# A change to a kernel

A Trainium2 kernel in raw Bass. Each change is traced through the code before it is run; then its result is given, and at the end why.

## The inputs

From the reference program:

~~~python
kernel_name = 'mk_seq_preln_d1_jaxref_r8_e7e0e7'
~~~

The reference program's inputs, by name, type and shape:

~~~text
L0_attn_x: float32 [8, 512, 128]
L0_attn_Wq: float32 [128, 1024]
L0_attn_bq: float32 [1024]
L0_attn_Wkv: float32 [128, 2048]
L0_attn_bkv: float32 [2048]
L0_attn_Wo: float32 [1024, 128]
L0_attn_bo: float32 [128]
L0_ffn_w1s: float32 [128, 512]
L0_ffn_w2s: float32 [128, 512]
L0_ffn_w3s: float32 [512, 128]
L0_ffn_W1: float32 [8, 128, 512]
L0_ffn_W2: float32 [8, 128, 512]
L0_ffn_W3: float32 [8, 512, 128]
L0_ffn_Wg: float32 [128, 8]
~~~

## The kernel

This version passes the check below. Parts that the changes do not touch are left out, as marked.

~~~python
from contextlib import ExitStack
import concourse.bass as bass
from concourse import mybir
F32 = mybir.dt.float32
F32R = mybir.dt.float32r
BF16 = mybir.dt.bfloat16
F16 = mybir.dt.float16
U32 = mybir.dt.uint32
I32 = mybir.dt.int32
ALU = mybir.AluOpType
ACT = mybir.ActivationFunctionType
AX_X = mybir.AxisListType.X
P = 128
BATCH, SEQ, EMB = 8, 512, 128
HEADS, DHEAD = 16, 64
HALF = DHEAD // 2
GROUP = P // HALF
GROUPS = HEADS // GROUP
QT = SEQ // P
UNITS = [[(0, 0), (1, 0), (1, 1)], [(2, k) for k in range(3)], [(3, k) for k in range(4)]]
NU = len(UNITS)
STEPS = GROUP * NU
BSTEPS = GROUPS * STEPS
GW = GROUP * DHEAD
TILES = BATCH * QT
EPS = 1e-5
EXPERTS, INTER = 8, 512
TOKENS = BATCH * SEQ
ROW = EMB + 1
NOBODY = TOKENS
RTILES = TILES + EXPERTS - 1
SLOTS = RTILES * P
CHUNK = INTER // P
RING = 8
AHEAD = 2
# ... lines 36 to 41 stand in the diff
def chunks_of(hg, last=False):
    kinds = [OT0, OT1, WO]
    kinds += [] if last and hg == GROUPS - 1 else [QB, V01, V23]
    kinds += [] if last and hg >= GROUPS - 2 else [KA, KB, QA]
    kinds += {1: [BACK, LN2] if last else [BACK, LN2, LNT], 2: [LG]}.get(hg, [])
    return sorted(kinds, key=lambda k: (SLOT_OF[k], -k))
def chunks_before(hg, kind, last=False):
    return sum(len(chunks_of(i, last)) for i in range(hg)) + chunks_of(hg, last).index(kind)
CHUNKS_PER_BATCH = sum(len(chunks_of(i)) for i in range(GROUPS))
assert CHUNKS_PER_BATCH % 2 == 0
def chunk_at(b, hg, kind, last=False):
    n = chunks_before(hg, kind, last)
    return FIRST_CHUNKS + CHUNKS_PER_BATCH * b + n, (FIRST_CHUNKS + n) % 2
def first_chunk(m):
# ... lines 56 to 59 left out
def attention(nc, ctx, x, wqk, wv, wo, bqk, bv, bo, tables, x_res, xn2, logits, xt2_all, zeros_to, consts):
    def sb(name, shape, dt):
        return ctx.enter_context(nc.sbuf_tensor(name, shape, dt))
    def sem(name):
        return ctx.enter_context(nc.semaphore(name))
    NG = GROUPS
    wqk_hi = sb("wqk_hi", [P, NG, 4, P], F16)
    wqk_lo = sb("wqk_lo", [P, NG, 4, P], F16)
    wv_hi = sb("wv_hi", [P, NG, GW], F16)
    wv_lo = sb("wv_lo", [P, NG, GW], F16)
    wo_hi = sb("wo_hi", [P, 2 * NG, EMB], F16)
    wo_lo = sb("wo_lo", [P, 2 * NG, EMB], F16)
    wo_raw = xn2[:, :, :].rearrange("p t r -> p (t r)")[:, 0:2 * NG * EMB].rearrange("p (g m) -> p g m", m=EMB)
    rope = sb("rope", [P, 2, 2, 2, SEQ], F32)
    bqk_s = sb("bqk_s", [P, NG, 4], F32)
# ... lines 75 to 81 left out
    acc = sb("acc", [P, SEQ], F32)
# ... lines 83 to 85 left out
    mhalf = sb("mhalf", [P, QT], F32)
    wait_pad = sb("wait_pad", [P, 1], F32)
    rstd = sb("rstd", [P, QT], F32)
    xn = sb("xn", [P, QT, EMB], F32)
    stats2 = sb("stats2", [P, QT, 6], F32)
    mv2 = sb("mv2", [P, QT, 2], F32)
    veps2 = sb("veps2", [P, QT], F32)
    rstd2 = sb("rstd2", [P, QT], F32)
    xn2_t = sb("xn2_t", [P, QT, EMB], F32)
    xt2 = sb("xt2", [P, SEQ], F32)
    wg_s = sb("wg_s", [P, EXPERTS], F32)
    xt_hi = sb("xt_hi", [P, 2, SEQ], F16)
    xt_lo = sb("xt_lo", [P, 2, SEQ], F16)
    k_half = sb("k_half", [P, 2, SEQ], F32)
# ... lines 100 to 115 stand in the diff
    w_down, wo_down = (down[:, i:i + 1].bitcast(F32) for i in range(2))
    w_pieces = ((wqk_hi, wqk_lo, 0, 1), (wv_hi, wv_lo, 0, 1), (wqk_hi, wqk_lo, 1, 2), (wqk_hi, wqk_lo, 2, NG), (wv_hi, wv_lo, 1, NG))
    def w_piece(k):
        hi, lo, g0, g1 = w_pieces[k]
        first, wide = (0, 4 * P) if hi is wqk_hi else (NG * 4 * P, GW)
        flat = (lambda t: t[:, g0:g1, :, :].rearrange("p g k m -> p (g k m)")) if hi is wqk_hi else (
            lambda t: t[:, g0:g1, :].rearrange("p g m -> p (g m)"))
        return flat(hi), flat(lo), w_raw[:, first + g0 * wide:first + g1 * wide]
# ... lines 124 to 129 stand in the diff
    o_sb = sb("o_sb", [P, QT, GW], F32)
    ot_hi = sb("ot_hi", [P, 2, QT, P], F16)
    ot_lo = sb("ot_lo", [P, 2, QT, P], F16)
    with ExitStack() as pctx:
        ps_s = pctx.enter_context(nc.psum_tensor("ps_s", [P, 2, 512], F32))
        ps_pt = pctx.enter_context(nc.psum_tensor("ps_pt", [P, 2, 512], F32))
        ps_o = pctx.enter_context(nc.psum_tensor("ps_o", [P, 2, 2, GW], F32))
        ps_m = pctx.enter_context(nc.psum_tensor("ps_m", [P, 2, 512], F32))
        in_qkv = sem("in_qkv")
        in_rope = sem("in_rope")
        in_w = sem("in_w")
        in_next = sem("in_next")
        in_x0 = sem("in_x0")
        in_x = sem("in_x")
# ... lines 144 to 146 left out
        wsplit = sem("wsplit")
# ... lines 148 to 160 left out
        kbd = sem("kbd")
        kmul = sem("kmul")
        qmul = sem("qmul")
        qad = sem("qad")
        qam = sem("qam")
        radd = sem("radd")
        rhi = sem("rhi")
        rlo = sem("rlo")
        stacked = [sem(f"stacked{h}") for h in range(GROUP)]
        wsum = sem("wsum")
        wnorm = sem("wnorm")
        scaling = sem("scaling")
        scaled = sem("scaled")
        wosum = sem("wosum")
# ... lines 175 to 185 stand in the diff
        ptlo = sem("ptlo")
        pvd = sem("pvd")
        zeroed = sem("zeroed")
        rec = sem("rec")
        normed = sem("normed")
        otd = sem("otd")
        otl = sem("otl")
        woh = sem("woh")
        wol = sem("wol")
        added = sem("added")
        resd = sem("resd")
        block = pctx.enter_context(nc.Block())
        def tiles_of(u):
            blocks = UNITS[u]
# ... lines 200 to 205 left out
        def _(sp):
            xr = x.rearrange("b (t p) e -> p (b t) e", p=P)
            sp.dma_start(x_res[:, QT:2 * QT, :], xr[:, 0:QT, :]).then_inc(in_x0, 16)
            sp.dma_start(w_raw[:, 0:4 * NG * P], wqk).then_inc(in_qkv, 16)
            sp.dma_start(w_raw[:, 4 * NG * P:4 * NG * P + NG * GW], wv).then_inc(in_qkv, 16)
            sp.dma_start(ident[:, :], tables["ident"]).then_inc(in_qkv, 16)
            sp.dma_start(bqk_s[:, :, :], bqk).then_inc(in_qkv, 16)
            sp.dma_start(rope[:, :, :, :, :], tables["rope"]).then_inc(in_rope, 16)
            for dst, src in ((wo_raw.rearrange("p g m -> p (g m)"), wo), (bv_s[:, :], bv),
                             (bo_s[:, :], bo.rearrange("(e o) -> e o", o=1)), (ident_b[:, :], tables["ident_b"]),
                             (causal[:, :], tables["causal"]), (wg_s[:, :], tables["wg"])):
                sp.dma_start(dst, src).then_inc(in_w, 16)
            next_consts = [name for name in consts if name != "ident"]
            for name in next_consts:
                sp.dma_start(consts[name][:, :], tables[name]).then_inc(in_next, 16)
            sp.dma_start(x_res[:, 2 * QT:, :], xr[:, QT:, :]).then_inc(in_x, 16)
            def stack_head(G, h):
                used = STEPS * (G - 1) + NU * (h + 1)
                if not isinstance(G, int):
                    used = sp.snap(used)
                if h == 0:
                    sp.wait_ge(rlo, 2 * G + 2)
# ... lines 228 to 237 stand in the diff
            def save_xn2(b):
                dst = xn2[:, bass.ds(b * QT, QT), 0:EMB] if isinstance(b, int) else xn2_slot(b)
                x_off = b * (P * SEQ) if isinstance(b, int) else sp.snap(b * (P * SEQ))
                sp.wait_ge(ln2, 13 * b + 13)
                sp.dma_start(dst, xn2_t[:, :, :]).then_inc(xn2_saved, 16)
                x_dst = bass.AP(tensor=xt2_all.tensor, offset=x_off, ap=[[SEQ, P], [1, SEQ]])
                sp.wait_ge(xt2d, b + 1)
                sp.dma_start(x_dst, xt2[:, :]).then_inc(xt2_saved, 16)
            def xn2_slot(b):
                full = xn2[:, 0:QT, 0:EMB]
                return bass.AP(tensor=full.tensor, offset=sp.snap(b * (QT * ROW)), ap=[list(a) for a in full.ap])
            def batch(b, last):
                for hg in range(NG - 1 if last else NG):
                    for h in range(GROUP):
# ... lines 252 to 256 left out
            for h in range(GROUP):
# ... lines 258 to 267 left out
        def _(pool):
            nc.gpsimd.memset(mhalf[:, :], -0.5).then_inc(const, 1)
            nc.gpsimd.memset(ones_f[:, :], 1.0).then_inc(const, 1)
# ... lines 271 to 277 left out
            def rstd_of(b):
                if 0 < b:
                    pool.wait_ge(ln, 13 * b + 8)
                    nc.gpsimd.tensor_scalar(veps[:, :], mv[:, :, 1], EPS, X_UP ** -2, ALU.add, ALU.mult).then_inc(ln, 1)
                pool.wait_ge(ln, 13 * b + 9)
                nc.gpsimd.tensor_tensor(rstd[:, :], veps[:, :], mhalf[:, :], ALU.pow).then_inc(ln_rstd, 1)
            def rstd2_of(b):
                if b < BATCH:
                    pool.wait_ge(ln2, 13 * b + 8)
                    nc.gpsimd.tensor_scalar(veps2[:, :], mv2[:, :, 1], EPS, 1.0, ALU.add, ALU.mult).then_inc(ln2, 1)
                pool.wait_ge(ln2, 13 * b + 9)
                nc.gpsimd.tensor_tensor(rstd2[:, :], veps2[:, :], mhalf[:, :], ALU.pow).then_inc(ln2_rstd, 1)
            def normalised(out, slot, mv, rstd, ln, ln_rstd, n):
# ... lines 291 to 295 left out
                nc.gpsimd.tensor_tensor(out[:, :, :], out[:, :, :], by_row(rstd[:, :]), ALU.mult).then_inc(ln, 2)
# ... lines 297 to 305 left out
            def k_products(G):
                for ab in range(2):
                    pool.wait_ge(kbd, 2 * G + ab + 1)
                    nc.gpsimd.tensor_tensor(prod[:, 0, ab, :, :], k_half[:, ab:ab + 1, :].broadcast_to([P, 2, SEQ]),
                                            rope[:, 0, ab, :, :], ALU.mult).then_inc(kmul, 1)
            def q_first(G):
                pool.wait_ge(qad, G - 1)
                pool.wait_ge(radd, 2 * G)
                nc.gpsimd.tensor_tensor(prod[:, 1, 0, :, :], qa_half[:, :].unsqueeze(1).broadcast_to([P, 2, SEQ]),
                                        rope[:, 1, 0, :, :], ALU.mult).then_inc(qam, 1)
            def rotate(G, kq):
                if kq:
                    pool.wait_ge(qam, G)
                pool.wait_ge(qmul if kq else kmul, G + 3 if kq else 2 * G + 2)
                pool.wait_ge(rlo, 2 * (G - 1) + kq + 1)
                nc.gpsimd.tensor_tensor(rot[:, kq, :, :], prod[:, kq, 0, :, :], prod[:, kq, 1, :, :],
# ... lines 322 to 340 stand in the diff
                high(G, 1)
                q_low(G)
                if norm is not None:
                    norm_rows(norm)
                if next_k:
                    q_first(G + 1)
                if norm2 is not None:
                    norm2_rows(norm2)
                if next_k:
                    k_products(G + 1)
                    rotate(G + 1, 0)
                    high(G + 1, 0)
                    k_low(G + 1)
            def batch(b, last):
                for hg in range(NG):
                    if not (last and hg == NG - 1):
# ... lines 357 to 363 stand in the diff
            high(1, 0)
            k_low(1)
            for b in range(BATCH):
                batch(b, b == BATCH - 1)
            rstd2_of(BATCH)
        @block.scalar
        def _(act):
# ... lines 371 to 377 stand in the diff
            def xt_high(b, at):
                m, bank = at
                act.wait_ge(chunk, m + 1)
                nc.scalar.copy(xt_hi[:, b % 2, :], ps_m[:, bank, :]).then_inc(xt_h, 1)
            def xt2_copy(b, at):
                m, bank = at
                act.wait_ge(chunk, m + 1)
                act.wait_ge(xt2_saved, 16 * b + 16)
                nc.scalar.copy(xt2[:, :], ps_m[:, bank, :]).then_inc(xt2d, 1)
            def high(G, kq):
                act.wait_ge(radd, 2 * G + kq + 1)
                nc.scalar.copy(halves[G % 2][:, :, kq, :], rot[:, kq, :, :]).then_inc(rhi, 1)
            def k_bias(G, ab, hg, at, first):
                m, bank = at
                act.wait_ge(chunk, m + 1)
                if not first:
                    act.wait_ge(kmul, 2 * (G - 1) + ab + 1)
                nc.scalar.activation(k_half[:, ab, :], ps_m[:, bank, :], ACT.Identity, bias=bqk_s[:, hg, ab:ab + 1]).then_inc(kbd, 1)
            def q_bias(G, hg, at):
                m, bank = at
                act.wait_ge(chunk, m + 1)
                act.wait_ge(qam, G - 1)
                nc.scalar.activation(qa_half[:, :], ps_m[:, bank, :], ACT.Identity, bias=bqk_s[:, hg, QA:QA + 1]).then_inc(qad, 1)
            def v_first(G, c, par, at, first):
                m, bank = at
                act.wait_ge(chunk, m + 1)
                if not first:
                    act.wait_ge(pvd, STEPS * (G - 1) + 3)
                nc.scalar.activation(v_parts[:, par, 0, 2 * c:2 * c + 2, :].rearrange("p t d -> p (t d)"), ps_m[:, bank, :],
                                     ACT.Copy, scale=V_DOWN).then_inc(v1, 1)
            def exp(n, j):
                u, h, par = place(j)
                act.wait_ge(maxed, n + 1)
# ... lines 411 to 416 stand in the diff
                u = j % NU
                act.wait_ge(turned, n + 4)
                act.wait_ge(pvd, n + 1)
                nc.scalar.copy(pt_hi[u][:, :, :].rearrange("p k q -> p (k q)"),
                               ps_pt[:, j % 2, 0:len(UNITS[u]) * P]).then_inc(pthi, 1)
            def ot_copy(c, at):
                m, bank = at
                act.wait_ge(chunk, m + 1)
                nc.scalar.copy(ot_hi[:, :, 2 * c:2 * c + 2, :].rearrange("p f t q -> p f (t q)"),
                               ps_m[:, bank, :].rearrange("p (f q) -> p f q", f=2)).then_inc(otd, 1)
            def batch(b, last):
                for hg in range(NG):
                    tail = last and hg == NG - 1
# ... lines 430 to 440 left out
                            for c in range(2):
                                if t == SLOT_OF[(V01, V23)[c]]:
                                    v_first(G, c, (hg + 1) % 2, chunk_at(b, hg, (V01, V23)[c], last), False)
                        if t == SLOT_OF[QA] and not (last and hg >= NG - 2):
                            q_bias(G + 1, (hg + 2) % NG, chunk_at(b, hg, QA, last))
                        for kind in (KA, KB):
                            if t == SLOT_OF[kind] and not (last and hg >= NG - 2):
                                k_bias(G + 1, kind, (hg + 2) % NG, chunk_at(b, hg, kind, last), False)
                        if hg == 1 and t == SLOT_OF[LN2]:
                            xt2_copy(b, chunk_at(b, hg, LN2, last))
                        if hg == 1 and not last and t == SLOT_OF[LNT]:
                            xt_high(b + 1, chunk_at(b, hg, LNT, last))
            xt_high(0, first_chunk(0))
# ... lines 454 to 461 stand in the diff
            w_high(2)
            for c in range(2):
                v_first(0, c, 0, first_chunk(5 + c), True)
            act.wait_ge(in_w, 96)
            nc.scalar.activation(probs[2][:, :].bitcast(BF16).rearrange("p (g m) -> p g m", m=EMB), wo_raw, ACT.Square,
                                 accum_out=w_sum[:, 1:2]).then_inc(wosum, 1)
            high(0, 0)
            for ab in range(2):
                k_bias(1, ab, 1, first_chunk(8 + ab), False)
            high(0, 1)
            for k in range(3, len(w_pieces)):
                w_high(k)
            act.wait_ge(woscaled, 1)
            nc.scalar.activation(wo_hi[:, :, :], wo_raw, ACT.Copy, scale=wo_up).then_inc(woh, 1)
# ... lines 476 to 484 left out
        def _(dve):
# ... lines 486 to 499 left out
            def ln_veps(n, mv, veps, ln, shrink):
                dve.wait_ge(ln, 13 * n + 8)
                nc.vector.tensor_scalar(veps[:, :], mv[:, :, 1], EPS, shrink, ALU.add, ALU.mult).then_inc(ln, 1)
            def ln_apply(slot, n, out, mv, rstd, ln, ln_rstd):
                dve.wait_ge(ln_rstd, n + 1)
                xs = x_res[:, bass.ds(slot * QT, QT), :]
                for t in range(QT):
                    nc.vector.tensor_scalar(out[:, t, :], xs[:, t, :], mv[:, t, 0:1], rstd[:, t:t + 1],
                                            ALU.subtract, ALU.mult).then_inc(ln, 1)
            def take_logits(b, at):
                m, bank = at
                dve.wait_ge(chunk, m + 1)
                nc.vector.tensor_copy(logits[:, bass.ds(b * QT, QT), :].rearrange("p t e -> p (t e)"),
                                      ps_m[:, bank, 0:QT * EXPERTS]).then_inc(lgd, 1)
            def xt_low(b, bank):
                dve.wait_ge(xt_h, b + 1)
                nc.vector.tensor_tensor(xt_lo[:, b % 2, :], ps_m[:, bank, :], xt_hi[:, b % 2, :], ALU.subtract).then_inc(xt_l, 1)
            def q_products(G, ab, hg, at, first):
                m, bank = at
                dve.wait_ge(chunk, m + 1)
                if not first:
                    dve.wait_ge(radd, 2 * G)
                nc.vector.scalar_tensor_tensor(
# ... lines 523 to 535 stand in the diff
                    if i:
                        dve.wait_ge(ready, min(i, 4))
                    kinds = {} if then is None else {"op1": then}
                    nc.vector.tensor_scalar(out, src, x, y, op, **kinds).then_inc(ready, 1)
                dve.wait_ge(ready, 6)
                nc.vector.tensor_scalar(down[:, k:k + 1], n[4], 23, None, ALU.logical_shift_left).then_inc(ready, 1)
                nc.vector.tensor_scalar(up[:, k:k + 1], n[5], 23, None, ALU.logical_shift_left).then_inc(ready, 1)
                dve.wait_ge(ready, 8)
            def w_low(k):
                hi, lo, raw = w_piece(k)
                dve.wait_ge(wsplit_hi, k + 1)
                nc.vector.scalar_tensor_tensor(out=lo, in0=raw, scalar=w_up, in1=hi, op0=ALU.mult, op1=ALU.subtract).then_inc(wsplit, 1)
            def v_low(G, c, par, bank):
                dve.wait_ge(v1, 2 * G + c + 1)
                vp = v_parts[:, par, :, 2 * c:2 * c + 2, :].rearrange("p k t d -> p k (t d)")
                nc.vector.scalar_tensor_tensor(out=vp[:, 1, :], in0=ps_m[:, bank, :], scalar=V_DOWN, in1=vp[:, 0, :],
                                               op0=ALU.mult, op1=ALU.subtract).then_inc(v2, 1)
            def rowmax(n, j):
# ... lines 554 to 561 stand in the diff
                nc.vector.tensor_tensor(pt_lo[u][:, :, :].rearrange("p k q -> p (k q)"), ps_pt[:, j % 2, 0:len(UNITS[u]) * P],
                                        pt_hi[u][:, :, :].rearrange("p k q -> p (k q)"), ALU.subtract).then_inc(ptlo, 1)
            def reciprocals(g, par):
                dve.wait_ge(expd, STEPS * g + STEPS + 3)
                nc.vector.reciprocal(recip[:, :, :], rowsum[:, par, :, :]).then_inc(rec, 1)
                dve.wait_ge(rec, g + 1)
            def normalise(g, c):
                dve.wait_ge(pvd, STEPS * g + (STEPS - NU + 1 if c == 0 else STEPS) + 3)
                nc.vector.tensor_tensor(
                    o_sb[:, 2 * c:2 * c + 2, :].rearrange("p t (h d) -> p (t h) d", d=DHEAD),
                    ps_o[:, c, :, :].rearrange("p t (h d) -> p (t h) d", d=DHEAD),
                    recip[:, 2 * c:2 * c + 2, :].rearrange("p t h -> p (t h)").unsqueeze(2).broadcast_to([P, 2 * GROUP, DHEAD]),
                    ALU.mult).then_inc(normed, 1)
            def ot_low(G, c, at):
# ... lines 576 to 578 left out
                nc.vector.tensor_tensor(ot_lo[:, :, 2 * c:2 * c + 2, :].rearrange("p f t q -> p f (t q)"),
                                        ps_m[:, bank, :].rearrange("p (f q) -> p f q", f=2), hi, ALU.subtract).then_inc(otl, 1)
            def accumulate(hg, ordinal, at):
                m, bank = at
                dve.wait_ge(chunk, m + 1)
                if hg == 0:
                    nc.vector.tensor_scalar(acc[:, :], ps_m[:, bank, :], bias_col[:, :], None, ALU.add).then_inc(added, 1)
                else:
                    dve.wait_ge(added, ordinal + 1)
                    nc.vector.tensor_tensor(acc[:, :], ps_m[:, bank, :], acc[:, :], ALU.add).then_inc(added, 1)
            def residual(slot, at):
# ... lines 590 to 592 left out
                nc.vector.scalar_tensor_tensor(out=xs, in0=ps_m[:, bank, :], scalar=o_down[:, :], in1=xs, op0=ALU.mult,
# ... lines 594 to 621 left out
                        if t == STEPS - 2:
                            reciprocals(g, hg % 2)
                        if hg == 1:
                            if t == 4:
                                dve.wait_ge(resd, b + 1)
                                nc.vector.memset(wait_pad[:, :], 0.0)
                                ln_stats(b, b, stats2, mv2, ln2)
                        if hg == 2 and t == SLOT_OF[LG]:
                            take_logits(b, chunk_at(b, hg, LG, last))
                        if hg == 0 and t == 3 and not last:
                            ln_stats(b + 2, b + 1, stats, mv, ln)
                        if hg == 1 and not last and t == SLOT_OF[LNT]:
                            xt_low(b + 1, chunk_at(b, hg, LNT, last)[1])
            dve.wait_ge(in_x0, 16)
# ... lines 636 to 653 stand in the diff
            for c in range(2):
                v_low(0, c, 0, first_chunk(5 + c)[1])
            for kq in range(2):
                dve.wait_ge(qmul if kq else kmul, 2)
                nc.vector.tensor_tensor(rot[:, kq, :, :], prod[:, kq, 0, :, :], prod[:, kq, 1, :, :], ALU.add).then_inc(radd, 1)
# ... lines 659 to 670 stand in the diff
            dve.wait_ge(bsum, 1)
            nc.vector.scalar_tensor_tensor(out=bias_col[:, :], in0=ps_s[:, 0, 0:1], scalar=bo_s[:, :], in1=o_up[:, :],
                                           op0=ALU.add, op1=ALU.mult).then_inc(biased, 1)
            dve.wait_ge(woh, 1)
            nc.vector.scalar_tensor_tensor(out=wo_lo[:, :, :], in0=wo_raw, scalar=wo_up, in1=wo_hi[:, :, :],
                                           op0=ALU.mult, op1=ALU.subtract).then_inc(wol, 1)
            for n in range(3):
                rowmax(n, n)
            pt_low(0, 0)
            dve.wait_ge(in_x, 16)
            for b in range(BATCH):
                batch(b, b == BATCH - 1)
            normalise(NG * BATCH - 1, 1)
            for c in range(2):
# ... lines 685 to 694 left out
        def _(pe):
# ... lines 696 to 730 left out
            def project_qk(kind, hg, bank, x):
                split3(ps_m[:, bank, :], wqk_hi[:, hg, kind, :], wqk_lo[:, hg, kind, :], xt_hi[:, x, :], xt_lo[:, x, :]).then_inc(chunk, 1)
            def project_v(c, hg, bank, x):
                for u in range(2):
                    t = 2 * c + u
                    last = split3(ps_m[:, bank, u * GW:(u + 1) * GW], xt_hi[:, x, t * P:(t + 1) * P], xt_lo[:, x, t * P:(t + 1) * P],
# ... lines 737 to 744 left out
            def turn_x(b, xn, ln, bank):
                pe.wait_ge(ln, 13 * b + 13)
                for t in range(QT):
                    last = nc.tensor.transpose(ps_m[:, bank, t * P:(t + 1) * P], xn[:, t, :], ident[:, :])
                last.then_inc(chunk, 1)
            def router(b, bank):
                pe.wait_ge(xt2d, b + 1)
                for t in range(QT):
                    last = nc.tensor.matmul(ps_m[:, bank, t * EXPERTS:(t + 1) * EXPERTS], xt2[:, t * P:(t + 1) * P], wg_s[:, :],
                                            start=True, stop=True)
                last.then_inc(chunk, 1)
            def turn_o(c, n_norm, bank):
                pe.wait_ge(normed, n_norm)
                for u in range(2):
                    for f in range(2):
                        k = 2 * f + u
                        last = nc.tensor.transpose(ps_m[:, bank, k * P:(k + 1) * P], o_sb[:, 2 * c + u, f * P:(f + 1) * P], ident[:, :])
                last.then_inc(chunk, 1)
            def out_project(hg, f, bank):
                w = 2 * hg + f
                return split3(ps_m[:, bank, :], wo_hi[:, w, :], wo_lo[:, w, :], ot_hi[:, f, :, :].rearrange("p t q -> p (t q)"),
                              ot_lo[:, f, :, :].rearrange("p t q -> p (t q)"), start=(f == 0), stop=(f == 1))
            def turn_back(bank):
                for t in range(QT):
                    last = nc.tensor.transpose(ps_m[:, bank, t * P:(t + 1) * P], acc[:, t * P:(t + 1) * P], ident[:, :])
                last.then_inc(chunk, 1)
            def scores(n, j, g):
# ... lines 772 to 775 left out
                st = stack[h]
                for i, cols in tiles_of(u):
                    q0, w = i * P, (i + 1) * P
                    for part in (1, 2):
                        nc.tensor.matmul(ps_s[:, j % 2, cols], st[:, part, q0:q0 + P], st[:, 0, 0:w], start=(cols.start == 0 and part == 1),
                                         stop=False, skip_group_check=True)
                for i, cols in tiles_of(u):
                    last = nc.tensor.matmul(ps_s[:, j % 2, cols][:, i * P:(i + 1) * P], ident_b[:, :], causal[:, :], start=False,
                                            stop=True, skip_group_check=True)
                last.then_inc(scored, 1)
            def turn_p(n, j):
# ... lines 787 to 789 left out
                for k in range(len(UNITS[u])):
                    last = nc.tensor.transpose(ps_pt[:, j % 2, k * P:(k + 1) * P], probs[u][:, k * P:(k + 1) * P], ident[:, :])
                last.then_inc(turned, 1)
            def values(n, j, g):
                u, h, par = place(j)
# ... lines 795 to 799 left out
                for blk, (i, k) in enumerate(UNITS[u]):
                    out = ps_o[:, i // 2, i % 2, h * DHEAD:(h + 1) * DHEAD]
                    for pt, parts in ((pt_hi[u], (0, 1)), (pt_lo[u], (0,))):
                        for v in parts:
                            last = nc.tensor.matmul(out, pt[:, blk, :], v_parts[:, par, v, k, h * DHEAD:(h + 1) * DHEAD],
# ... lines 805 to 833 left out
                        if not (last and j + 3 >= BSTEPS):
                            scores(n + 3, j + 3, g + (t + 3) // STEPS)
                        wo_bank = chunk_at(b, hg, WO, last)[1]
                        if t == SLOT_OF[WO]:
                            out_project((hg + NG - 1) % NG, 1, wo_bank).then_inc(chunk, 1)
                        for kind in chunks_of(hg, last):
                            if t == SLOT_OF[kind] and kind != WO:
                                bank_read(kind, g, hg, b, last)
                                issue(kind, g, hg, b, chunk_at(b, hg, kind, last)[1])
                        if t == SLOT_OF[WO] - 1:
                            bank_read(WO, g, hg, b, last)
                            pe.wait_ge(otl, 2 * g + 2)
                            out_project((hg + NG - 1) % NG, 0, wo_bank)
                        values(n, j, g)
# ... lines 848 to 855 stand in the diff
            for m, (kind, hg, read, value) in enumerate((
                    (KB, 0, xt_l, 1), (QA, 0, kbd, 1), (QB, 0, kbd, 2), (V01, 0, qmul, 1),
                    (V23, 0, qmul, 2), (QA, 1, v2, 1), (KA, 1, v2, 2), (KB, 1, qmul, 3))):
                if kind == V01:
                    pe.wait_ge(wsplit, 2)
                if kind == QA and hg == 1:
                    pe.wait_ge(wsplit, 3)
                pe.wait_ge(read, value)
                project(kind, hg, m % 2)
            pe.wait_ge(in_w, 96)
            for k in range(2 * NG):
                last = nc.tensor.matmul(ps_s[:, 0, 0:1], wo_raw[:, k, :], bv_s[:, k:k + 1], start=(k == 0), stop=(k == 2 * NG - 1))
            last.then_inc(bsum, 1)
            pe.wait_ge(wosum, 1)
            nc.tensor.matmul(ps_s[:, 1, 0:1], ones_f[:, :], w_sum[:, 1:2], start=True, stop=True).then_inc(wonorm, 1)
            pe.wait_ge(wsplit, len(w_pieces))
# ... lines 872 to 891 left out
def mixture(nc, ctx, x_res, xn2, logits, xt2_all, routed, base, w_shared, w_experts, consts, out):
    def sb(name, shape, dt):
        return ctx.enter_context(nc.sbuf_tensor(name, shape, dt))
    def sem(name):
        return ctx.enter_context(nc.semaphore(name))
    E, T = EXPERTS, TILES
    WALL = 3 * INTER
# ... lines 899 to 901 left out
    w_raw = sb("w_raw", [P, 2, WALL], F32)
# ... lines 903 to 920 left out
    xt_raw = sb("xt_raw", [P, 2, SEQ], F32)
    xt_hi = sb("fxt_hi", [P, 2, SEQ], F32R)
    xt_lo = sb("fxt_lo", [P, 2, SEQ], F32R)
# ... lines 924 to 984 left out
    def _(sp):
        for v in range(2):
# ... lines 987 to 989 left out
            sp.dma_start(w_raw[:, v, :], w_experts[v]).then_inc(in_w[v], 16)
# ... lines 991 to 994 left out
        def pair(k, last):
            for v in range(2):
                b = 2 * k + v
                if not last:
                    e_off = (b + 2) * (P * WALL)
                    x_off = (b + 3) * (P * SEQ)
                    sp.wait_ge(sxl, b + 1)
                    sp.dma_start(xt_raw[:, v, :], bass.AP(tensor=xt2_all.tensor, offset=x_off, ap=[[SEQ, P], [1, SEQ]])
                                 ).then_inc(in_x[v], 16)
                    sp.wait_ge(wlo, b + 1)
                    sp.dma_start(w_raw[:, v, :], bass.AP(tensor=w_experts.tensor, offset=e_off, ap=[[WALL, P], [1, WALL]])
                                 ).then_inc(in_w[v], 16)
            for v in range(2):
                b = 2 * k + v
                dst, src = base[bass.ds(b * SEQ, SEQ), :], x_res[:, bass.ds((b + 1) * QT, QT), :]
                dst = dst.rearrange("(t p) e -> p t e", p=P)
# ... lines 1011 to 1013 left out
                sp.dma_start(dst, src).then_inc(based, 16)
# ... lines 1015 to 1031 left out
    def _(pool):
        nc.gpsimd.memset(yt[:, 1, :], 0.0).then_inc(zero, 1)
        pool.wait_ge(slotted, 2)
        for b in range(BATCH):
# ... lines 1036 to 1040 left out
            for first in range(0, WALL, PIECE):
                part = slice(first, first + PIECE)
                ins = nc.gpsimd.tensor_tensor(we_lo[:, b, part], w_raw[:, b % 2, part], we_hi[:, b, part].bitcast(F32), ALU.subtract)
# ... lines 1044 to 1072 left out
    def _(act):
# ... lines 1074 to 1087 left out
        def w_high(k, v):
            act.wait_ge(in_w[v], 16 * k + 16)
            e = 2 * k + v
            nc.scalar.copy(we_hi[:, bass.ds(e, 1), :].rearrange("p o w -> p (o w)"), w_raw[:, v, :]).then_inc(whi, 1)
# ... lines 1092 to 1142 left out
    def _(dve):
# ... lines 1144 to 1161 left out
        link(V.tensor_reduce(top[:, :], lg, AX_X, ALU.max))
        link(V.tensor_tensor(hit[:, :, :], lg, by_t(top), ALU.is_equal))
        link(V.tensor_tensor(hit[:, :, :], hit[:, :, :], by_e(rev), ALU.mult))
        link(V.tensor_reduce(top[:, :], hit[:, :, :], AX_X, ALU.max))
# ... lines 1166 to 1175 left out
        src, d = 0, 1
        while d < T:
            V.tensor_copy(cum[1 - src][:, :, 0:d], cum[src][:, :, 0:d])
            link(V.tensor_tensor(cum[1 - src][:, :, d:], cum[src][:, :, d:], cum[src][:, :, 0:T - d], ALU.add))
            src, d = 1 - src, 2 * d
        link(V.tensor_tensor(excl[:, :, :], counts, cum[src][:, :, :], ALU.subtract))
        link(V.tensor_scalar(count_i[:, :], cum[src][:, :, T - 1], float(P - 1), None, ALU.add))
# ... lines 1183 to 1191 left out
        link(V.scalar_tensor_tensor(out=hit[:, :, :], in0=by_e(starts), scalar=float(P), in1=hit[:, :, :],
                                    op0=ALU.mult, op1=ALU.add))
        link(V.tensor_tensor(hit[:, :, :], hit[:, :, :], hot[:, :, :], ALU.mult))
        link(V.tensor_reduce(slot_f[:, :], hit[:, :, :], AX_X, ALU.add))
# ... lines 1196 to 1199 left out
        link(V.tensor_reduce(owner_f[:, :], past[:, :, :], AX_X, ALU.add))
        V.tensor_scalar(owner[:, :], owner_f[:, :], float(E - 1), None, ALU.min).then_inc(owned, 1)
        def multiply(s, p):
            dve.wait_ge(sg, s + 1)
            V.tensor_tensor(hid[:, p, :], ps_h[:, p, 1, :], gate[:, p, :], ALU.mult).then_inc(shm, 1)
# ... lines 1205 to 1234 left out
        def row_multiply(j, v):
            dve.wait_ge(rg, j + 1)
            V.tensor_tensor(hid[:, v % 2, :], ps_h[:, v % 2, 1, :], gate[:, v % 2, :], ALU.mult).then_inc(rhm, 1)
# ... lines 1238 to 1264 left out
    def _(pe):
# ... lines 1266 to 1275 left out
        def hidden(s, v, c):
            pe.wait_ge(shm, s + 1)
            for w in range(2):
                cols = slice(w * INTER + c * P, w * INTER + (c + 1) * P)
                last = split3(ps_h[:, c % 2, w, :], ws_hi[:, cols], ws_lo[:, cols], xt_hi[:, v, :], xt_lo[:, v, :], True, True)
# ... lines 1281 to 1338 left out
        def row_project(j, v, e):
            pe.wait_ge(rhl, j + 2)
            pe.wait_ge(ra, j + 1)
            for c in range(CHUNK):
                cols = slice(c * P, (c + 1) * P)
                w3 = slice(2 * INTER + c * EMB, 2 * INTER + (c + 1) * EMB)
                both = we[:, :, bass.ds(e, 1), w3].rearrange("p s o w -> p s (o w)")
                nc.tensor.matmul(ps_y[:, v % 2, 0:2 * EMB].rearrange("p (s w) -> p s w", s=2), ht_hi[:, v % 2, cols], both,
                                 start=(c == 0), stop=False)
                last = nc.tensor.matmul(ps_y[:, v % 2, 0:EMB], ht_lo[:, v % 2, cols],
# ... lines 1349 to 1375 left out
def build(nc, t, out):
# ... lines 1377 to 1379 left out
    xt2_all = dram("xt2_all", [BATCH + 1, P, SEQ])
    with ExitStack() as ctx:
        sb = lambda name, shape, dt: ctx.enter_context(nc.sbuf_tensor(name, shape, dt))
# ... lines 1383 to 1394 left out
def kernel(**inputs):
    import numpy as np
    import concourse.bacc as _bacc
    from concourse import mybir as _mybir
    from concourse.bass_utils import run_bass_kernel_spmd as _run
    a = {k: np.ascontiguousarray(v) for k, v in inputs.items()}
    D, H = DHEAD, HEADS
    def halves(w):
        w = w.reshape(w.shape[0], GROUPS, GROUP, 2, HALF)
        return w.transpose(0, 1, 3, 2, 4).reshape(w.shape[0], GROUPS, 2, P)
    wq, wkv = a["L0_attn_Wq"], a["L0_attn_Wkv"]
    wqk = np.concatenate([halves(wkv[:, :H * D]), halves(wq)], axis=2).reshape(P, -1)
    bqk = np.concatenate([halves(a["L0_attn_bkv"][None, :H * D]), halves(a["L0_attn_bq"][None])], axis=2)
    inv = (np.float32(1.0) / np.float32(10000.0) ** (np.arange(0, D, 2, dtype=np.float32) / np.float32(D))).astype(np.float32)
# ... lines 1409 to 1415 stand in the diff
        "x_in": a["L0_attn_x"], "wqk": wqk, "wv": wkv[:, H * D:],
        "wo": a["L0_attn_Wo"].reshape(2 * GROUPS, P, EMB).transpose(1, 0, 2).reshape(P, -1),
        "bqk": bqk[0].transpose(2, 0, 1), "bv": a["L0_attn_bkv"][H * D:].reshape(2 * GROUPS, P).T, "bo": a["L0_attn_bo"],
        "rope": rope, "ident": np.eye(P, dtype=np.float32), "ident_b": np.eye(P).astype(ml_dtypes.bfloat16),
        "causal": np.where(k > q, NEG, 0.0).astype(ml_dtypes.bfloat16),
    }
    def expert(w1, w2, w3):
        lead = w1.shape[:-2]
        w3 = np.moveaxis(w3.reshape(*lead, CHUNK, P, EMB), -3, -2).reshape(*lead, P, CHUNK * EMB)
        return np.concatenate([w1, w2, w3], axis=-1)
    arrays.update({
        "wg": a["L0_ffn_Wg"], "w_shared": expert(a["L0_ffn_w1s"], a["L0_ffn_w2s"], a["L0_ffn_w3s"]),
        "w_experts": expert(a["L0_ffn_W1"], a["L0_ffn_W2"], a["L0_ffn_W3"]),
        "tri": (q < k).astype(ml_dtypes.bfloat16), "ones_b": np.ones((P, P), ml_dtypes.bfloat16),
        "rev": np.tile(np.arange(EXPERTS, 0, -1, dtype=np.float32), (P, 1)),
        "tile_no": np.tile(np.arange(RTILES, dtype=np.float32), (P, 1)),
        "token_no": (np.arange(TILES)[None, :] * P + np.arange(P)[:, None]).astype(np.uint32),
    })
    arrays = {k: np.ascontiguousarray(v) for k, v in arrays.items()}
# ... lines 1435 to 1440 left out
~~~

## The check

Each version is built for the chip and then run in the instruction-level simulator with its race detector on. The run must end, and the outputs must be finite and agree with the reference within bounds. A version can fail by a data race, a semaphore race, a deadlock, NaN or inf, wrong values, a read of memory that it has not written, or a refusal by the build. The simulator fills memory that was never written with NaN and refuses most reads of bytes that still belong to an earlier tile.

## Change 1, to the kernel above

~~~diff
--- before.py
+++ after.py
@@ -36,6 +36,8 @@
 NEG = -1e30
 X_UP = 2.0 ** 12
 V_DOWN = 2.0 ** -16
+ROPE_DOWN = 2.0 ** -16
+SCORE_UP = DHEAD ** 0.5 * (X_UP * ROPE_DOWN) ** 2
 KA, KB, QA, QB, OT0, OT1, V01, V23, WO, BACK, LNT, LN2, LG = range(13)
 SLOT_OF = {QB: 0, OT0: 1, OT1: 2, BACK: 3, LNT: 7, QA: 4, KA: 5, KB: 6, WO: 8, V01: 9, V23: 10, LN2: 11, LG: 11}
 FIRST_CHUNKS = 10
@@ -100,16 +102,16 @@
     qa_half = sb("qa_half", [P, SEQ], F32)
     prod = sb("prod", [P, 2, 2, 2, SEQ], F32)
     rot = sb("rot", [P, 2, 2, SEQ], F32)
-    halves = [sb(f"halves{i}", [P, 2, 4, SEQ], F32R) for i in range(2)]
-    stack = [sb(f"stack{h}", [P, 3, SEQ], F32R) for h in range(GROUP)]
+    halves = [sb(f"halves{i}", [P, 2, 4, SEQ], F16) for i in range(2)]
+    stack = [sb(f"stack{h}", [P, 3, SEQ], F16) for h in range(GROUP)]
     v_parts = sb("v_parts", [P, 2, 2, QT, GW], F16)
-    w_raw = halves[1][:, :, :, :].rearrange("p a k s -> p (a k s)").bitcast(F32)[:, 0:NG * (4 * P + GW)]
-    w_sum = sb("w_sum", [P, 2], F32)
+    w_raw = sb("aw_raw", [P, NG * (4 * P + GW)], F32)[:, :]
+    w_sum = sb("w_sum", [P, 3], F32)
     ones_f = sb("ones_f", [P, P], F32)
     expo = sb("expo", [P, 2, 6], I32)
     up = sb("up", [P, 2], I32)
     down = sb("down", [P, 2], I32)
-    rope_down = sb("rope_down", [P, 1], F32)
+    exp_down = sb("exp_down", [P, 1], F32)
     o_up = sb("o_up", [P, 1], F32)
     o_down = sb("o_down", [P, 1], F32)
     w_up, wo_up = (up[:, i:i + 1].bitcast(F32) for i in range(2))
@@ -124,6 +126,7 @@
     probs = [sb(f"probs{u}", [P, len(UNITS[u]) * P], F32) for u in range(NU)]
     pt_hi = [sb(f"pt_hi{u}", [P, len(UNITS[u]), P], F16) for u in range(NU)]
     pt_lo = [sb(f"pt_lo{u}", [P, len(UNITS[u]), P], F16) for u in range(NU)]
+    lowest = sb("lowest", [P, 2, QT, GROUP], F32)
     negmax = sb("negmax", [P, 2, QT, GROUP], F32)
     rowsum = sb("rowsum", [P, 2, QT, GROUP], F32)
     recip = sb("recip", [P, QT, GROUP], F32)
@@ -175,11 +178,11 @@
         wonorm = sem("wonorm")
         woscaling = sem("woscaling")
         woscaled = sem("woscaled")
-        roped = sem("roped")
         v1 = sem("v1")
         v2 = sem("v2")
         scored = sem("scored")
         maxed = sem("maxed")
+        found = sem("found")
         expd = sem("expd")
         turned = sem("turned")
         pthi = sem("pthi")
@@ -228,10 +231,10 @@
                 if not isinstance(G, int) or G > 0:
                     sp.wait_ge(scored, used)
                 for ab in range(2):
-                    src = halves[G % 2][HALF * h:HALF * (h + 1), ab, :, :].bitcast(F32)
-                    dst = stack[h][HALF * ab:HALF * (ab + 1), :, :].bitcast(F32)
+                    src = halves[G % 2][HALF * h:HALF * (h + 1), ab, :, :]
+                    dst = stack[h][HALF * ab:HALF * (ab + 1), :, :]
                     sp.dma_start(dst, src[:, 0:3, :]).then_inc(stacked[h], 16)
-                    low = stack[h][2 * HALF + HALF * ab:2 * HALF + HALF * (ab + 1), :, :].bitcast(F32)
+                    low = stack[h][2 * HALF + HALF * ab:2 * HALF + HALF * (ab + 1), :, :]
                     back = bass.AP(tensor=src.tensor, offset=src.offset + 3 * SEQ,
                                    ap=[list(src.ap[0]), [-SEQ, 3], [1, SEQ]])
                     sp.dma_start(low, back).then_inc(stacked[h], 16)
@@ -322,19 +325,17 @@
                                         ALU.add).then_inc(radd, 1)
             def high(G, kq):
                 pool.wait_ge(radd, 2 * G + kq + 1)
-                if G == 1:
-                    pool.wait_ge(wsplit, len(w_pieces))
                 if G > 1:
                     for h in range(GROUP):
                         pool.wait_ge(stacked[h], 64 * (G - 1))
                 nc.gpsimd.tensor_copy(halves[G % 2][:, :, kq, :], rot[:, kq, :, :]).then_inc(rhi, 1)
             def k_low(G):
                 pool.wait_ge(rhi, 2 * G + 1)
-                nc.gpsimd.tensor_tensor(halves[G % 2][:, :, 3, :], rot[:, 0, :, :], halves[G % 2][:, :, 0, :].bitcast(F32),
+                nc.gpsimd.tensor_tensor(halves[G % 2][:, :, 3, :], rot[:, 0, :, :], halves[G % 2][:, :, 0, :],
                                         ALU.subtract).then_inc(rlo, 1)
             def q_low(G):
                 pool.wait_ge(rhi, 2 * G + 2)
-                nc.gpsimd.tensor_tensor(halves[G % 2][:, :, 2, :], rot[:, 1, :, :], halves[G % 2][:, :, 1, :].bitcast(F32),
+                nc.gpsimd.tensor_tensor(halves[G % 2][:, :, 2, :], rot[:, 1, :, :], halves[G % 2][:, :, 1, :],
                                         ALU.subtract).then_inc(rlo, 1)
             def group_work(G, norm=None, norm2=None, next_k=True):
                 rotate(G, 1)
@@ -357,7 +358,7 @@
                         group_work(NG * b + hg + 1, b + 1 if hg == 0 and not last else None,
                                    b if hg == 1 else None, not (last and hg == NG - 2))
             rstd_of(0)
-            pool.wait_ge(roped, 2)
+            pool.wait_ge(in_rope, 16)
             k_products(0)
             k_products(1)
             rotate(1, 0)
@@ -371,7 +372,9 @@
             act.sem_inc(expd, 3)
             act.wait_ge(in_qkv, 64)
             squares = rot[:, :, :, :].rearrange("p k h s -> p (k h s)").bitcast(BF16)
-            nc.scalar.activation(squares[:, 0:NG * (4 * P + GW)], w_raw, ACT.Square, accum_out=w_sum[:, 0:1]).then_inc(wsum, 1)
+            nc.scalar.activation(squares[:, 0:4 * NG], bqk_s[:, :, :].rearrange("p g k -> p (g k)"), ACT.Square,
+                                 accum_out=w_sum[:, 2:3]).then_inc(wsum, 1)
+            nc.scalar.activation(squares[:, 4 * NG:4 * NG + NG * (4 * P + GW)], w_raw, ACT.Square, accum_out=w_sum[:, 0:1]).then_inc(wsum, 1)
             def w_high(k):
                 hi, _, raw = w_piece(k)
                 nc.scalar.activation(hi, raw, ACT.Copy, scale=w_up).then_inc(wsplit_hi, 1)
@@ -411,6 +414,7 @@
                 act.wait_ge(turned, n + 1)
                 for i, cols in tiles_of(u):
                     last = nc.scalar.activation(probs[u][:, cols], ps_s[:, j % 2, cols], ACT.Exp, bias=negmax[:, par, i, h:h + 1],
+                                                scale=exp_down[:, :],
                                                 accum_out=rowsum[:, par, i, h:h + 1])
                 last.then_inc(expd, 1)
             def pt_high(n, j):
@@ -454,8 +458,6 @@
             act.wait_ge(scaled, 1)
             for k in range(2):
                 w_high(k)
-            act.wait_ge(in_rope, 16)
-            nc.scalar.activation(rope[:, 0, :, :, :], rope[:, 0, :, :, :], ACT.Copy, scale=rope_down[:, :]).then_inc(roped, 1)
             act.wait_ge(scaled, 2)
             for ab in range(2):
                 k_bias(0, ab, 0, first_chunk(1 + ab), True)
@@ -523,13 +525,13 @@
                     out=prod[:, 1, ab, :, :], in0=ps_m[:, bank, :].rearrange("p (o s) -> p o s", o=1).broadcast_to([P, 2, SEQ]),
                     scalar=bqk_s[:, hg, QA + ab:QA + ab + 1], in1=rope[:, 1, ab, :, :],
                     op0=ALU.add, op1=ALU.mult).then_inc(qmul, 1)
-            def scales(k, norm, done, ready):
+            def scales(k, norm, done, ready, least):
                 dve.wait_ge(done, 1)
                 n = [expo[:, k, i:i + 1] for i in range(6)]
                 steps = ((n[0], norm.bitcast(I32), 23, None, ALU.arith_shift_right, None),
                          (n[1], n[0], 1, None, ALU.add, None),
                          (n[2], n[1], 1, None, ALU.arith_shift_right, None),
-                         (n[3], n[2], 13, -1, ALU.max, ALU.mult),
+                         (n[3], n[2], least, -1, ALU.max, ALU.mult),
                          (n[4], n[3], -1, 49, ALU.mult, ALU.add),
                          (n[5], n[3], 205, None, ALU.add, None))
                 for i, (out, src, x, y, op, then) in enumerate(steps):
@@ -554,8 +556,11 @@
                 u, h, par = place(j)
                 dve.wait_ge(scored, n + 1)
                 for i, cols in tiles_of(u):
-                    last = nc.vector.tensor_reduce(negmax[:, par, i, h:h + 1], ps_s[:, j % 2, cols], AX_X, ALU.max, negate=True)
-                last.then_inc(maxed, 1)
+                    last = nc.vector.tensor_reduce(lowest[:, par, i, h:h + 1], ps_s[:, j % 2, cols], AX_X, ALU.max, negate=True)
+                last.then_inc(found, 1)
+                i0, i1 = UNITS[u][0][0], UNITS[u][-1][0] + 1
+                dve.wait_ge(found, n + 1)
+                nc.vector.tensor_scalar(negmax[:, par, i0:i1, h], lowest[:, par, i0:i1, h], exp_down[:, :], None, ALU.mult).then_inc(maxed, 1)
             def pt_low(n, j):
                 u = j % NU
                 dve.wait_ge(pthi, n + 1)
@@ -636,18 +641,15 @@
             ln_stats(1, 0, stats, mv, ln)
             ln_veps(0, mv, veps, ln, X_UP ** -2)
             ln_apply(1, 0, xn, mv, rstd, ln, ln_rstd)
-            scales(0, ps_m[:, 1, 0:1], wnorm, scaling)
-            nc.vector.tensor_scalar(rope_down[:, :], w_down, 1.0 / X_UP, None, ALU.mult).then_inc(scaled, 1)
+            scales(0, ps_m[:, 1, 0:1], wnorm, scaling, 40)
+            nc.vector.tensor_scalar(exp_down[:, :], w_down, w_down, 1.0 / SCORE_UP, ALU.mult, ALU.mult).then_inc(scaled, 1)
             w_low(0)
             xt_low(0, 0)
             bqk_flat = bqk_s[:, :, :].rearrange("p g k -> p (g k)")
             nc.vector.tensor_scalar(bqk_flat, bqk_flat, w_up, X_UP, ALU.mult, ALU.mult).then_inc(scaled, 1)
             w_low(1)
             dve.wait_ge(in_rope, 16)
-            dve.wait_ge(scaled, 1)
-            rope_q = rope[:, 1, :, :, :].rearrange("p a h s -> p (a h s)")
-            nc.vector.tensor_scalar(rope_q, rope_q, rope_down[:, :], None, ALU.mult).then_inc(roped, 1)
-            dve.wait_ge(roped, 2)
+            dve.wait_ge(scaled, 2)
             for ab in range(2):
                 q_products(0, ab, 0, first_chunk(3 + ab), True)
             w_low(2)
@@ -659,12 +661,12 @@
             q_products(1, 0, 1, first_chunk(7), False)
             for kq in range(2):
                 dve.wait_ge(rhi, kq + 1)
-                nc.vector.tensor_tensor(halves[0][:, :, 2 if kq else 3, :], rot[:, kq, :, :], halves[0][:, :, kq, :].bitcast(F32),
+                nc.vector.tensor_tensor(halves[0][:, :, 2 if kq else 3, :], rot[:, kq, :, :], halves[0][:, :, kq, :],
                                         ALU.subtract).then_inc(rlo, 1)
             dve.wait_ge(in_w, 96)
             for k in range(3, len(w_pieces)):
                 w_low(k)
-            scales(1, ps_s[:, 1, 0:1], wonorm, woscaling)
+            scales(1, ps_s[:, 1, 0:1], wonorm, woscaling, 13)
             nc.vector.tensor_scalar(o_up[:, :], w_up, wo_up, X_UP * V_DOWN, ALU.mult, ALU.mult).then_inc(woscaled, 1)
             nc.vector.tensor_scalar(o_down[:, :], w_down, wo_down, 1.0 / (X_UP * V_DOWN), ALU.mult, ALU.mult).then_inc(woscaled, 1)
             dve.wait_ge(woscaled, 2)
@@ -848,8 +850,9 @@
             pe.wait_ge(const, 7)
             pe.wait_ge(in_qkv, 64)
             turn_x(0, xn, ln, 0)
-            pe.wait_ge(wsum, 1)
-            nc.tensor.matmul(ps_m[:, 1, 0:1], ones_f[:, :], w_sum[:, 0:1], start=True, stop=True).then_inc(wnorm, 1)
+            pe.wait_ge(wsum, 2)
+            nc.tensor.matmul(ps_m[:, 1, 0:1], ones_f[:, :], w_sum[:, 2:3], start=True, stop=False)
+            nc.tensor.matmul(ps_m[:, 1, 0:1], ones_f[:, :], w_sum[:, 0:1], start=False, stop=True).then_inc(wnorm, 1)
             pe.wait_ge(wsplit, 1)
             pe.wait_ge(xt_l, 1)
             project(KA, 0, 1)
@@ -1409,7 +1412,7 @@
     ang = np.arange(SEQ, dtype=np.float32)[:, None] * inv[None, :]
     cos, sin = (np.tile(f(ang).astype(np.float32).T, (GROUP, 1)) for f in (np.cos, np.sin))
     rope = np.stack([np.stack([np.stack([cos, sin], 1), np.stack([-sin, cos], 1)], 1) * s
-                     for s in (np.float32(1.0), np.float32(D ** -0.5))], 1).astype(np.float32)
+                     for s in (np.float32(ROPE_DOWN), np.float32(ROPE_DOWN))], 1).astype(np.float32)
     import ml_dtypes
     q, k = np.arange(P)[:, None], np.arange(P)[None, :]
     arrays = {
~~~

### Trace

**Step 1: hunks.**
- Constants: `ROPE_DOWN`, `SCORE_UP`.
- Buffers: `halves` and `stack` go F32R to F16; `w_raw` becomes its own `aw_raw`; `w_sum` gets a third column; `exp_down` replaces `rope_down`; `lowest` is added.
- Semaphores: `roped` goes, `found` comes.
- `stack_head`: bitcasts dropped on both DMA ends.
- Pool: the `wsplit` wait in `high` goes; `k_low`/`q_low` read F16; `k_products` is gated by `in_rope`.
- ACT: a second Square for the biases; `scale=exp_down` in `exp`; the rope scaling removed.
- DVE: `scales` takes `least`; `exp_down` computed; `rowmax` in two stages; rope scaling removed.
- PE: `wsum` 2, two accumulating matmuls into `ps_m` bank 1.
- Host: rope tables both carry `ROPE_DOWN`.

**Step 2: space, names and semaphores.** `halves` shrinks by 2 x 8192 bytes per partition and `stack` by 4 x 3072, which is 28672 in all. `aw_raw` takes 4 x (512 + 256) x 4 = 12288 and `lowest` 128. The sum falls. The name `aw_raw` differs from the mixture's `w_raw`. One semaphore leaves and one arrives, so the count stands. Whether a left-out line still names `roped` or `rope_down` cannot be seen.

**Step 3: is the removed `wsplit` wait still needed by pool?** It protected `w_raw`, which lay in `halves[1]`, from `high(1, 0)`. `w_raw = sb("aw_raw", ...)` now has its own bytes, so nothing is overwritten. `squares` still lies over `rot`: ACT writes it before `wsum`, and PE waits `wsum` 2 before `wnorm`. DVE waits `wnorm` in `scales`, before its first `rot` write. Pool's `rotate(1, 0)` waits `rlo` 1, which that DVE stream raises later still. Ordered.

**Step 4: bias Square and norm.** `act.wait_ge(in_qkv, 64)` covers four DMAs of 16: wqk, wv, ident, bqk. So `bqk_s` has landed. Output columns 0:16 and 16:3088 of `squares` fit in 2 x 2 x 512 x 2 = 4096 BF16 elements and do not overlap. Each Square has its own `accum_out` column, 2 and 0. PE waits for both, then column 2 starts and column 0 accumulates in `ps_m[:, 1, 0:1]`. The first clears the bank's bits and the second adds, which is the PSUM rule of the Trainium skill; no other group lies between. Does the in-place scaling of `bqk_s` on DVE collide with the Square's read? It follows `scales(0, ..., wnorm, ...)`, which follows `wsum` 2. No.

**Step 5: the rope path.** Both rope producers are gone, leaving only the DMA. Pool waits `in_rope` 16 before `k_products(0)`, and DVE waits the same before `q_products`. No engine writes `rope` now. DVE's `q_products` also read `bqk_s`, written by the second `scaled` increment; `dve.wait_ge(scaled, 2)` covers that same-engine read. Count of `scaled`: `exp_down` gives 1, the biases give 2. ACT waits 1 before `w_high` and 2 before `k_bias`. No cycle: DVE's `w_low(0)` needs `wsplit_hi` 1, which needs only `scaled` 1.

**Step 6: `exp_down` readers.** It is written from `w_down` after the `dve.wait_ge(ready, 8)` that ends `scales`. ACT's `exp` comes long after its wait for `scaled` 2; DVE's `rowmax` comes after its own. The operands are an in0 of [P, 1], a [P, 1] scalar and an immediate, legal for the engine. `exp` takes a scale and a bias as per-partition operands, which an ACTIVATE permits.

**Step 7: `rowmax`.** Trip n=0, j=0: unit 0 has rows i=0 and 1, so two reduces write `lowest[..., 0, 0]` and `[..., 1, 0]`; the last raises `found` to 1. i0=0, i1=2; the wait is for 1, and the scalar op writes both `negmax` entries and raises `maxed` to 1. n=1: blocks of row 2 only, so i0=2, i1=3, `found` 2. The last unit gives 3:4. A middle trip n=100 needs 101, and each call raises once. The Vector page says that same-engine read-after-write needs a semaphore; the `found` wait is that one. Is the second reduce's increment enough for the first? DVE is strict FIFO, so yes. The `negmax` write falls after the same `scored` wait as before, and `exp` waits `maxed` n+1, now carried by the writer of `negmax`.

**Step 8: scaling algebra.** k' = k · w_up · 2^12 · 2^-16, and q' likewise. PSUM holds q·k · w_up² · 2^-8. `SCORE_UP` = 8 · 2^-8 = 2^-5, so `exp_down` = w_down² · 32, and the product is q·k/8. The removed D**-0.5 on the host is thus restored. Then exp(exp_down·s − exp_down·max) is the wanted softmax.

**Step 9: does F16 overflow?** With E the norm's exponent, n2 = 64 + floor(E/2) and w_up = 2^(14 − floor(E/2)), so w_up times the Frobenius norm is below 2^15. The norm now includes the biases. A rotated pair is at most that norm times sqrt(129), about 11.36, times 2^-4: below 2^15 · 0.71 = 23265, under 65504. The low part is `rot` minus high. For ordinary weights k' is some tens, so the low part sits near 0.01, where F16 still holds 11 bits; the pair carries about 22 bits.

**Step 10: mask and `least`.** −1e30 is near −2^99.6. With `least` 40, w_up is at most 2^38, so `exp_down` is at least 2^-71 and the mask stays below −2^28: exp gives 0. Unscaled scores stay under about 4e10, far from the mask and from overflow. Each row keeps its diagonal, so rowsum is not zero. `scales(1, ..., 13)` keeps its old limit.

**Step 11: stack DMAs and matmuls.** Source and destination are both F16, so no cast arises on SP's hardware queue. `back` uses `src.offset + 3 * SEQ` and steps of −SEQ in elements of the same F16 tensor: parts 3, 2, 1. Forward gives 0, 1, 2. So part 0 is k high over k low, part 1 is q high over q low, part 2 is q low over q high; the two matmuls give all four products. Both operands are F16 and 512 columns fit a bank. `stacked` still receives 64 per group and head.

**Step 12: mixed dtypes on pool and DVE.** F32 minus F16 into F16 in `k_low`, `q_low` and the G=0 subtraction: streams are converted to fp32 and back, in SBUF. `high` on ACT and pool writes F16 before `rhi`, which the low steps await.

**Step 13: weighing.** No fault was met. The riskiest new access is `rowmax`'s read of `lowest` on the engine that has just written it, closed by `dve.wait_ge(found, n + 1)`; next is the F16 range, closed by the bias term in the norm. The forecast is that the version passes, with a small doubt over unseen lines.

Verdict before the run: it passes the check (chance of passing: 88 in 100).

### Result

The version failed with a semaphore race.

~~~text
SemaphoreRace: Pool (I-808) increments semaphore 129:rhi from 2 to 3 and is not ordered after DVE (I-5034)'s wait for it >= 2, which can be met by Activation (I-1896) (incremented it to 2) and also by this update: on hardware the wait may pass after either.
~~~

## Trying a fix

The message sets Pool's `rhi` increment from 2 to 3 against DVE's wait for 2, in the `for kq in range(2)` low loop. That wait should count ACT's `high(0, 0)` and `high(0, 1)`. Pool's `high(1, 0)` waits `radd` 3, its own, and `rotate(1, 0)` before it only `rlo` 1. DVE raises `rlo` 1 before its `rhi` 2 wait, so Pool may raise `rhi` in place of `high(0, 1)`. The deleted `wsplit` wait had ordered this too: DVE reaches `w_low(3)` after both lows. Pool's `k_low(1)` then has the same slip against SP's `rlo` 2 wait in `stack_head(0, h)`. Waiting for `rlo` 2 before `high(1, 0)` orders Pool after DVE's wait and after both DVE increments of `rlo`; a wait for `rhi` 2 would leave the second race.

~~~diff
--- before.py
+++ after.py
@@ -363,4 +363,5 @@
             k_products(1)
             rotate(1, 0)
+            pool.wait_ge(rlo, 2)
             high(1, 0)
             k_low(1)
~~~

DVE raises `rlo` to 2 only behind its `rhi` 2 wait, so Pool's `rhi` 3 and `rlo` 3 both become ordered. No count or buffer changes. A deadlock is unlikely: DVE's second low needs ACT's `high(0, 1)`, which needs Pool only as far as `k_products(0)`, already issued, and the deleted wait asked for a later DVE event. What remains is a fault that the race hid, in values or in left-out lines. Chance of passing: 87 in 100.

The patched version passed the check.

The run confirms that both orders hold under the check; the patched version was not run on a chip. The one wait cures the fault. Pool's `high(1, 0)` now starts only after DVE's q subtraction; no part of the change is lost. The same wait just before `rotate(1, 0)` would also order it, but would hold back `rotate(1, 0)`, which does not need it (not run). One correction: before it "only `rlo` 1" is false, since `rotate(1, 0)` also waits `kmul` 4. The warning about a wait for `rhi` 2 was not run.

## Why change 1 failed

The rule behind the message: an increment that a wait did not count is safe if ordered after the wait or after the increments counted. Before the change, `pool.wait_ge(wsplit, len(w_pieces))` supplied that order. `kmul` 4 does not: it needs ACT's `k_bias(1, ab)`, issued before `high(0, 1)`. On a chip the subtraction could read stale bytes, since engines meet only through semaphores (not run).

The trace in hindsight. Step 3 went wrong. It asked "is the removed `wsplit` wait still needed by pool?" and closed on memory: "has its own bytes, so nothing is overwritten". It assumed that the wait guarded only `w_raw`. It even noted that `rotate(1, 0)` waits `rlo` 1, but did not follow what `high(1, 0)` and then `k_low(1)` increment.

Step 12 repeated the gap with "writes F16 before `rhi`, which the low steps await": it took the count for the writer. Listing every incrementer of `rhi` and `rlo` beside the waits of DVE and SP would have shown both gaps. The printed prologues of ACT, DVE and Pool suffice for the first. The second also rests on SP's call of `stack_head` for G = 0, which stands in left-out lines, and no run reported it. Step 13's "No fault was met" falls with this. The exponent, range and mask arithmetic of steps 8 to 10 recounts correctly.

To carry over. When a wait is removed, for instance because its buffer has moved, list what else it ordered: for each semaphore that the freed instructions increment, check that every lower-valued wait, or the increments it counts, still come before that increment.
